# A change to a kernel

A Trainium2 kernel in Tile. Each change is traced through the code before it is run; then its result is given, and at the end why.

## The inputs

From the reference program:

~~~python
kernel_name = 'mk_gnn_resnorm_d4_gnn_r8_2e389d'
~~~

The reference program's inputs, by name, type and shape:

~~~text
x: float32 [12500, 32]
src: int32 [200000]
dst: int32 [200000]
edge_attr_10: float32 [200000, 10]
edge_attr_3: float32 [200000, 3]
edge_attr_5: float32 [200000, 5]
edge_weight: float32 [200000]
edge_weight1: float32 [200000, 1]
L0_gnn_W: float32 [6, 8, 8]
L1_gnn_lambda_max: float32 [1]
L1_gnn_cheb_W: float32 [96, 32]
L1_gnn_cheb_b: float32 [32]
L1_gnn_gat_W_src: float32 [32, 32]
L1_gnn_gat_b_src: float32 [32]
L1_gnn_gat_W_dst: float32 [32, 32]
L1_gnn_gat_b_dst: float32 [32]
L1_gnn_gat_attn: float32 [1, 32]
L2_gnn_W1: float32 [10, 16]
L2_gnn_W2: float32 [16, 896]
~~~

## The kernel

This version passes the check below. Parts that the changes do not touch are left out, as marked.

~~~python
# ... lines 1 to 5 stand in the diff
from concourse.bass import ds
from concourse.masks import make_identity
from concourse._compat import with_exitstack
F32 = mybir.dt.float32
I32 = mybir.dt.int32
I16 = mybir.dt.int16
BF16 = mybir.dt.bfloat16
AF = mybir.ActivationFunctionType
ALU = mybir.AluOpType
AX = mybir.AxisListType
PSUM = bass.MemoryType.PSUM
DRAM = bass.MemoryType.DRAM
PE = mybir.EngineType.PE
DVE = mybir.EngineType.DVE
P = 128
N, E, D, M = 12500, 200000, 32, 8
NB = -(-N // P)
NP = NB * P
TAIL = N - (NB - 1) * P
U, GT = 4, 4
C = U * GT
NTICK = -(-E // (C * P))
NT = NTICK * C
NG = NTICK * GT
# ... lines 30 to 35 stand in the diff
S3, S6, S10 = 1 / math.sqrt(3), 1 / math.sqrt(6), 1 / math.sqrt(10)
PW_S, PW_V = 0.17677669529663687, 0.25
INV_SQRT3, TANH_GAIN = 0.5773502691896258, 1.593
class Graph:
    def __init__(self, ctx, tc, a):
        nc = self.nc = tc.nc
        self.tc, self.a = tc, a
        const = ctx.enter_context(tc.tile_pool(name="const", bufs=1))
        self.ident = const.tile([P, P], F32, name="ident")
        make_identity(nc, self.ident)
        self.iota = const.tile([P, W * P], F32, name="iota")
        nc.gpsimd.iota(self.iota, pattern=[[1, W * P]], base=0, channel_multiplier=0,
                       allow_small_or_imprecise_dtypes=True)
        self.iotab = const.tile([P, W * P], BF16, name="iotab")
        nc.vector.tensor_copy(self.iotab, self.iota)
        self.pw = const.tile([P, W], F32, name="pw")
        nc.gpsimd.iota(self.pw, pattern=[[P, W]], base=0, channel_multiplier=1,
                       allow_small_or_imprecise_dtypes=True)
        self.dstf = const.tile([P, NG, U], F32, name="dstf")
        self.b0 = const.tile([P, NG], F32, name="b0")
        self.bcur = const.tile([P, NG], F32, name="bcur")
        self.bi = const.tile([1, NG], I32, name="bi")
        self.rel = const.tile([P, NG, U], F32, name="rel")
        self.relf = self.rel.rearrange("p g u -> p (g u)")
        rounds = const.tile([P, 1], I32, name="rounds")
        with tc.tile_pool(name="pre", bufs=1) as pre, \
                tc.tile_pool(name="preps", bufs=2, space=PSUM) as pps:
            dsti = pre.tile([P, NT], I32, name="dsti")
            nc.sync.dma_start(dsti, a["dst_col"])
            nc.vector.tensor_copy(self.dstf.rearrange("p g u -> p (g u)"), dsti)
            blk = pre.tile([P, NG, U], I32, name="blk")
            nc.vector.tensor_single_scalar(blk.rearrange("p g u -> p (g u)"), dsti, 7,
                                           op=ALU.arith_shift_right)
            mn = pre.tile([P, 2, NG], F32, name="mn")
            nc.vector.tensor_reduce(mn[:, 0, :], blk, AX.X, ALU.min)
            nc.vector.tensor_reduce(mn[:, 1, :], blk, AX.X, ALU.max)
            K = NG // 4
            mm = pre.tile([K, 8], F32, name="mm")
            for k in range(2):
                for c in range(4):
                    t = pps.tile([K, P], F32, name="t")
                    nc.tensor.transpose(t, mn[:, k, c * K:(c + 1) * K], self.ident)
                    nc.vector.tensor_reduce(mm[:, k * 4 + c:k * 4 + c + 1], t, AX.X,
                                            ALU.min if k == 0 else ALU.max)
            nc.vector.tensor_sub(mm[:, 4:8], mm[:, 4:8], mm[:, 0:4])
            span = pre.tile([P, NG], F32, name="span")
            for k, o in ((0, self.b0), (1, span)):
                bc = pps.tile([P, NG], F32, name="bc")
                for c in range(4):
                    nc.tensor.matmul(bc[:, c * K:(c + 1) * K],
                                     mm[:, k * 4 + c:k * 4 + c + 1].to_broadcast([K, P]),
                                     self.ident[:K, :K], start=True, stop=True)
                nc.vector.tensor_copy(o, bc)
            widest = pre.tile([P, 1], F32, name="widest")
            nc.vector.tensor_reduce(widest, span, AX.X, ALU.max)
# ... lines 91 to 96 stand in the diff
        nc, tc, a = self.nc, self.tc, self.a
        ng = len(gathers)
        iota = self.iota if dt is F32 else self.iotab
        width, tdt = gathers[0].shape[1], gathers[0].dtype
        nc.vector.tensor_copy(self.bcur, self.b0)
        with tc.tile_pool(name=f"{name}_pipe", bufs=1) as pool, \
                tc.tile_pool(name=f"{name}_oh", bufs=ohbufs) as ohp, tc.For_i(0, self.rounds, 1):
            nc.vector.tensor_copy(self.bi, self.bcur[0:1, :])
            nc.vector.scalar_tensor_tensor(
                self.rel, self.bcur[:, :, None].to_broadcast([P, NG, U]), -float(P), self.dstf,
                op0=ALU.mult, op1=ALU.add)
            if before is not None:
                before(self.bcur)
            nc.vector.tensor_scalar(self.bcur, self.bcur, float(W), float(NB), op0=ALU.add,
                                    op1=ALU.min)
            def load(pipe, s):
                idx = pipe.intermediate_tile([P, ng, C], I32, name="idx")
                nc.sync.dma_start(idx, a["ends"][ds(s, 1), :, 0:ng, :].rearrange("o p n c -> p (o n) c"))
                return idx
            def gather(pipe, s, idx):
                g = pipe.intermediate_tile([P, C, ng, width], tdt, name="g")
                for c in range(C):
                    for k, table in enumerate(gathers):
                        nc.gpsimd.indirect_dma_start(
                            out=g[:, c, k, :], out_offset=None, in_=table[:, :],
                            in_offset=bass.IndirectOffsetOnAxis(ap=idx[:, k, c:c + 1], axis=0))
                got = [g]
                for k, (shape, source) in enumerate(tiles):
                    t = pipe.intermediate_tile(shape, source(0).dtype, name=f"in{k}")
                    nc.sync.dma_start(t, source(s))
                    got.append(t)
                return tuple(got)
            def compute(pipe, s, got):
                g, *rest = got if isinstance(got, tuple) else (got,)
                def block(q):
                    return nc.values_load(self.bi[0:1, ds(s * GT + q, 1)], engines=engines,
                                          min_val=0, max_val=NB)
                def onehot(q):
                    oh = ohp.tile([P, U, W * P], dt, name="oh")
                    for u in range(U):
                        nc.vector.tensor_scalar(oh[:, u, :], iota,
                                                self.relf[:, ds(s * C + q * U + u, 1)], None,
                                                op0=ALU.is_equal)
                    return oh
                body(s, g, rest, block, onehot)
            tc.For_i_pipelined([load, gather, compute], 0, NTICK, 1, pool=pool, unroll=unroll,
                               staged_num_bufs=bufs)
    def add_to_nodes(self, psum, acc, b, oh, feat, width):
        nc = self.nc
        ps = psum.tile([P, W, width], F32, name="ps")
        for h in range(W):
            for u in range(U):
# ... lines 149 to 155 stand in the diff
        y3 = pool.tile([P, *outer, 3, n], BF16, name=f"{name}3")
    r = pool.tile([P, *outer, n], F32, name=f"{name}r")
    nc.scalar.copy(y3[:, :, 0, :], y)
    nc.vector.tensor_tensor(r, y, y3[:, :, 0, :], op=ALU.subtract)
    nc.scalar.copy(y3[:, :, 1, :], r)
    nc.vector.tensor_tensor(y3[:, :, 2, :], r, y3[:, :, 1, :], op=ALU.subtract)
    return y3
def layernorm(tc, x, add):
    nc = tc.nc
    with tc.tile_pool(name="ln", bufs=1) as pool:
        y = pool.tile([P, NB, D], F32, name="y")
        sq = pool.tile([P, NB, D], F32, name="sq")
        m = pool.tile([P, NB], F32, name="m")
        v = pool.tile([P, NB], F32, name="v")
        nc.vector.tensor_add(y, x, add)
        nc.vector.tensor_reduce(m, y, AX.X, ALU.add)
        nc.vector.tensor_scalar(m, m, -1.0 / D, None, op0=ALU.mult)
        nc.vector.tensor_tensor(y, y, m[:, :, None].to_broadcast([P, NB, D]), op=ALU.add)
        nc.scalar.activation(sq, y, AF.Square)
        nc.vector.tensor_reduce(v, sq, AX.X, ALU.add)
        nc.vector.tensor_scalar(v, v, 1.0 / D, EPS, op0=ALU.mult, op1=ALU.add)
        nc.scalar.activation(v, v, AF.Sqrt)
        nc.vector.reciprocal(v, v)
        nc.vector.tensor_tensor(x, y, v[:, :, None].to_broadcast([P, NB, D]), op=ALU.mult)
def store_table(nc, table, x):
    if len(x.shape) == 4:
        x = x.rearrange("p b k d -> p b (k d)")
    to = table.rearrange("(b p) d -> p b d", p=P)
    h = NB // 2
    nc.sync.dma_start(to[:, :h, :], x[:, :h, :])
    nc.scalar.dma_start(to[:, h:, :], x[:, h:, :])
@with_exitstack
def kernel_body(ctx: ExitStack, tc: tile.TileContext, a: dict, out: bass.AP):
    nc = tc.nc
    gr = Graph(ctx, tc, a)
    ident = gr.ident
    node = ctx.enter_context(tc.tile_pool(name="node", bufs=1))
    dram = ctx.enter_context(tc.tile_pool(name="tables", bufs=1, space=DRAM))
# ... lines 194 to 205 stand in the diff
    for lo, hi in ((0, half), (half, NB - 1)):
        nc.scalar.dma_start(x[:, lo:hi, :],
                            a["x"][lo * P:hi * P, :].rearrange("(b p) d -> p b d", p=P))
    nc.scalar.dma_start(x[:TAIL, NB - 1, :], a["x"][(NB - 1) * P:N, :])
    deg = node.tile([P, NB], F32, name="deg")
    dinv = node.tile([P, NB], F32, name="dinv")
    with tc.tile_pool(name="l0a", bufs=1) as outer:
        acc = outer.tile([P, NB, D + 1], F32, name="acc")
        with tc.tile_pool(name="l0", bufs=1) as one, tc.tile_pool(name="l0w", bufs=2) as work:
            accT = one.tile([F0, NBW * P], F32, name="accT")
            nc.vector.memset(accT, 0.0)
            wbig = one.tile([F0, D + 1], F32, name="wbig")
            nc.sync.dma_start(wbig, a["w0"])
            wsc = one.tile([F0, 1], F32, name="wsc")
# ... lines 220 to 226 stand in the diff
                    f0 = gx[:, :, 0:M]
                    f1 = gx[:, :, M:].rearrange("p c (m j) -> p c j m", j=3)
                    s1 = work.tile([P, C, 5], F32, name="s1")
                    nc.scalar.copy(s1[:, :, 0:3], sh[:, :, 1:4])
                    nc.scalar.copy(s1[:, :, 3:5], sh[:, :, 1:3])
                    fx = work.tile([P, C, 5, M], F32, name="fx")
                    nc.scalar.copy(fx[:, :, 0:3, :], f1)
                    nc.scalar.copy(fx[:, :, 3:5, :], f1[:, :, 0:2, :])
                    nc.gpsimd.memset(ft[:, :, F0 - 1:F0], 1.0)
                    def prod(o, p0, p1):
                        nc.vector.tensor_tensor(o, p0, p1, op=ALU.mult)
                    def cols(t, lo, n):
                        return t[:, :, lo:lo + n][:, :, :, None].to_broadcast([P, C, n, M])
                    def view(lo):
                        return ft[:, :, lo:lo + 3 * M].rearrange("p c (k m) -> p c k m", m=M)
                    prod(ft[:, :, 0:D], gx, sh[:, :, 0:1].to_broadcast([P, C, D]))
                    prod(view(32), f0[:, :, None, :].to_broadcast([P, C, 3, M]), cols(s1, 0, 3))
                    t3 = work.tile([P, C, M, 3], F32, name="t3")
                    prod(t3.rearrange("p c m j -> p c j m"), fx[:, :, 0:3, :], cols(s1, 0, 3))
                    nc.vector.tensor_reduce(ft[:, :, 56:64], t3, AX.X, ALU.add)
                    ta = work.tile([P, C, 3, M], F32, name="ta")
                    tb = work.tile([P, C, 3, M], F32, name="tb")
                    prod(ta, fx[:, :, 2:5, :], cols(s1, 1, 3))
                    prod(tb, fx[:, :, 1:4, :], cols(s1, 2, 3))
                    nc.vector.tensor_tensor(view(64), ta, tb, op=ALU.subtract)
                    a9 = work.tile([P, C, 9], F32, name="a9")
                    for lo, step, k in ((1, 2, 1), (2, 4, 0), (5, 2, 3)):
                        nc.scalar.copy(a9[:, :, lo:lo + step + 1:step],
                                       sh[:, :, 4 + k:5 + k].to_broadcast([P, C, 2]))
                    nc.scalar.mul(a9[:, :, 4:5], sh[:, :, 6:7], 2 * S3)
                    for at, op in ((0, ALU.subtract), (8, ALU.add)):
                        nc.vector.scalar_tensor_tensor(a9[:, :, at:at + 1], sh[:, :, 6:7], -S3,
                                                       sh[:, :, 8:9], op0=ALU.mult, op1=op)
                    tc_ = work.tile([P, C, 3, M], F32, name="tc")
                    for j in range(3):
                        o = (ta, tb, tc_)[j]
                        prod(o, fx[:, :, j:j + 1, :].to_broadcast([P, C, 3, M]), cols(a9, 3 * j, 3))
                    nc.vector.tensor_tensor(ta, ta, tb, op=ALU.add)
                    nc.vector.tensor_tensor(view(88), ta, tc_, op=ALU.add)
                    for q in range(GT):
                        b, oh = block(q), onehot(q)
                        ps = psum.tile([F0, W * P], F32, name="psT")
                        for u in range(U):
                            nc.tensor.matmul(ps, ft[:, q * U + u, :], oh[:, u, :], start=(u == 0),
                                             stop=(u == U - 1))
                        to = accT[:, ds(b * P, W * P)]
                        nc.vector.tensor_tensor(to, to, ps, op=ALU.add)
                gr.over_edges("l0", [a["x"]], [([P, C, 9], lambda s: a["sh"][ds(s, 1)].rearrange(
                    "o p c k -> p (o c) k"))], body, unroll=8)
            with tc.tile_pool(name="l0ps2", bufs=2, space=PSUM) as psum:
                per = 14
                for b in range(0, NB, per):
                    ps = psum.tile([P, per, D + 1], F32, name="pn")
                    for k in range(per):
                        nc.tensor.matmul(ps[:, k, :], accT[:, (b + k) * P:(b + k + 1) * P], wbig,
                                         start=True, stop=True)
                    nc.scalar.copy(acc[:, b:b + per, :], ps)
        nc.vector.tensor_scalar(deg, acc[:, :, D], 1.0, None, op0=ALU.max)
# ... lines 285 to 302 stand in the diff
        nc.sync.dma_start(wch, a["cheb_W"])
        wsd = one.tile([D, 2, D], F32, name="wsd")
        nc.sync.dma_start(wsd[:, 0, :], a["gat_W_src"])
        nc.sync.dma_start(wsd[:, 1, :], a["gat_W_dst"])
        bch = one.tile([P, D], F32, name="bch")
        nc.sync.dma_start(bch, a["cheb_b"][None, :].to_broadcast([P, D]))
        bsd = one.tile([P, 2, D], F32, name="bsd")
        nc.sync.dma_start(bsd[:, 0, :], a["gat_b_src"][None, :].to_broadcast([P, D]))
        nc.sync.dma_start(bsd[:, 1, :], a["gat_b_dst"][None, :].to_broadcast([P, D]))
        attn = one.tile([P, D], F32, name="attn")
        nc.sync.dma_start(attn, a["gat_attn"].to_broadcast([P, D]))
        lam = one.tile([P, 1], F32, name="lam")
        nc.sync.dma_start(lam, a["lambda_max"][None, :].to_broadcast([P, 1]))
        re = one.tile([P, 5], F32, name="re")
        nc.vector.reciprocal(re[:, 4:5], lam)
        nc.vector.tensor_scalar(re[:, 0:1], re[:, 4:5], -2.0, None, op0=ALU.mult)
        nc.vector.tensor_scalar(re[:, 1:2], re[:, 4:5], 2.0, -1.0, op0=ALU.mult, op1=ALU.add)
# ... lines 320 to 341 stand in the diff
                with tc.tile_pool(name=f"mm{layer}", bufs=3) as work, \
                        tc.tile_pool(name=f"mmps{layer}", bufs=2, space=PSUM) as psum:
                    for b in range(0, NB, 4):
                        n = min(4, NB - b)
                        pt = psum.tile([3 * D, 4, P], F32, name="pt")
                        for k in range(n):
                            nc.tensor.transpose(pt[:, k, :], X[:, b + k, :], ident)
                        xt = work.tile([3 * D, 4, P], F32, name="xt")
                        nc.scalar.copy(xt[:, :n, :], pt[:, :n, :])
                        po = psum.tile([P, 4, D], F32, name="po")
                        for k in range(n):
                            nc.tensor.matmul(po[:, k, :], xt[:, k, :], wch, start=True, stop=True)
                        nc.vector.tensor_tensor(h[:, b:b + n, :], po[:, :n, :],
                                                bch[:, None, :].to_broadcast([P, n, D]), op=ALU.add)
                    nc.vector.scalar_tensor_tensor(h, h, 0.01, h, op0=ALU.mult, op1=ALU.max)
        att = after.enter_context(tc.tile_pool(name="att", bufs=1))
        fd3 = att.tile([P, NBW, 3, D], BF16, name="fd3")
        nc.vector.memset(fd3[:, NB:, :, :], 0.0)
        with tc.tile_pool(name="gmm", bufs=3) as work, \
                tc.tile_pool(name="gmmps", bufs=2, space=PSUM) as psum:
            fs = work.tile([P, NB, D], F32, name="fs", bufs=1)
            fd = work.tile([P, NB, D], F32, name="fd", bufs=1)
            for b in range(0, NB, 4):
                n = min(4, NB - b)
                pt = psum.tile([D, 4, P], F32, name="pt")
                for k in range(n):
                    nc.tensor.transpose(pt[:, k, :], h[:, b + k, :], ident)
# ... lines 369 to 379 left out
        mx = att.tile([P, NBW], F32, name="mx")
        nc.vector.memset(mx, LOW)
        acc3 = att.tile([P, NBW, 3 * (D + 1)], F32, name="acc3")
# ... lines 383 to 388 left out
        with tc.tile_pool(name="selp", bufs=1) as sp:
# ... lines 390 to 393 left out
        with tc.tile_pool(name="gat", bufs=2) as work, \
                tc.tile_pool(name="gatpf", bufs=2, space=PSUM) as psf, \
                tc.tile_pool(name="gatpr", bufs=2, space=PSUM) as psr, \
                tc.tile_pool(name="gatpm", bufs=1, space=PSUM) as psm, \
                tc.tile_pool(name="gatps", bufs=2, space=PSUM) as psum:
# ... lines 399 to 402 left out
            def body(s, g, rest, block, onehot):
                row = rest[0]
# ... lines 405 to 409 left out
                for q in range(GT):
# ... lines 411 to 415 left out
                    ps = psf.tile([P, U, 3 * D], F32, name="pf")
# ... lines 417 to 430 left out
                l3 = split3(nc, work, "l", lg, (1, C))
                pt = psm.tile([3 * C, P], BF16, name="pt")
# ... lines 433 to 469 left out
                for q in range(GT):
                    oh = onehot(q)
                    ps = psum.tile([P, W, 3 * (D + 1)], F32, name="ps")
# ... lines 473 to 477 left out
                    for w in range(W):
                        to = acc3[:, ds(bs[q] + w, 1), :].rearrange("p o f -> p (o f)")
# ... lines 480 to 495 left out
    with tc.tile_pool(name="l2a", bufs=1) as outer:
        acc3 = outer.tile([P, NBW, 3 * D], F32, name="acc3")
        nc.vector.memset(acc3, 0.0)
        with tc.tile_pool(name="l2", bufs=1) as one:
# ... lines 500 to 502 left out
            R = P // U
# ... lines 504 to 507 left out
            with tc.tile_pool(name="w2p", bufs=1) as wp:
# ... lines 509 to 534 left out
            with tc.tile_pool(name="nv", bufs=1) as np_:
# ... lines 536 to 549 left out
            with tc.tile_pool(name="l2w", bufs=2) as work, tc.tile_pool(name="l2v", bufs=1) as work1, \
                    tc.tile_pool(name="l2pw", bufs=2, space=PSUM) as psw, \
                    tc.tile_pool(name="l2pt", bufs=1, space=PSUM) as pst, \
                    tc.tile_pool(name="l2pd", bufs=1, space=PSUM) as psd, \
                    tc.tile_pool(name="l2ps", bufs=2, space=PSUM) as psum:
                def body(s, g, rest, block, onehot):
                    row, emb = rest
# ... lines 557 to 559 left out
                    for q in range(GT):
# ... lines 561 to 564 left out
                        ps = psd.tile([P, U, 3 * D], F32, name="pd")
# ... lines 566 to 573 left out
                    ends = work1.tile([P, C, 2, D], F32, name="ends")
# ... lines 575 to 579 left out
                    xk = work.tile([P, C, 3, 2, M], F32, name="xk")
# ... lines 581 to 592 left out
                    pt = pst.tile([P, GT, P], F32, name="pt")
# ... lines 594 to 599 left out
                    pt = pst.tile([P, GT, P], F32, name="pt")
# ... lines 601 to 604 left out
                    pt = pst.tile([P, GT, P], F32, name="pt")
# ... lines 606 to 609 left out
                    for q in range(GT):
                        for v in range(0, U, 2):
                            pw = psw.tile([P, 2, 512], F32, name="pw")
                            for k in range(2):
                                rows = slice((v + k) * R, (v + k + 1) * R)
                                nc.tensor.matmul(pw[:, k, 0:384], zT[rows, q, :], wzf[rows, :],
                                                 start=True, stop=True)
                            for k in range(2):
                                rows = slice((v + k) * R, (v + k + 1) * R)
# ... lines 619 to 625 left out
                            for k in range(2):
                                c = q * U + v + k
                                nc.vector.tensor_tensor(
# ... lines 629 to 632 left out
                                    .to_broadcast([P, 3, 8, 16]), op=ALU.mult)
                            nc.vector.tensor_reduce(r[:, q * U + v:q * U + v + 2, :], p, AX.X, ALU.add)
# ... lines 635 to 638 left out
                    nc.vector.tensor_tensor(fv, r[:, :, 16:24, None].to_broadcast([P, C, M, 3]),
                                            n[:, :, None, :].to_broadcast([P, C, M, 3]), op=ALU.mult)
                    nc.vector.tensor_tensor(fv, fv, r[:, :, 24:48].rearrange("p c (k o) -> p c o k", k=3),
                                            op=ALU.add)
                    nc.vector.tensor_tensor(fv, fv, th[:, :, M:, None].to_broadcast([P, C, M, 3]),
                                            op=ALU.mult)
                    nc.scalar.copy(ft[:, :, 0:M], th[:, :, 0:M])
                    nc.vector.tensor_tensor(
                        ft, ft, norm[:, ds(s * C, C)][:, :, None].to_broadcast([P, C, D]), op=ALU.mult)
                    f3 = split3(nc, work1, "ft", ft, (C, D))
                    for q in range(GT):
                        gr.add_to_nodes(psum, acc3, bs[q], onehot(q),
                                        lambda u: f3[:, q * U + u].rearrange("p k d -> p (k d)"), 3 * D)
                gr.over_edges("l2", [tables[1]],
                              [([P, C * P], lambda s: row16[ds(s, 1), :].to_broadcast([P, C * P])),
                               ([U * 10, GT, P],
                                lambda s: a["emb"][ds(s, 1)].rearrange("o k q e -> k (o q) e"))],
                              body, engines=(DVE, PE), before=before, dt=BF16, unroll=4, bufs=2,
                              ohbufs=2)
        for k in (1, 2):
            nc.vector.tensor_tensor(acc3[:, :, 0:D], acc3[:, :, 0:D],
# ... lines 660 to 669 stand in the diff
    import numpy as np
    def edges(v, pad):
        v = np.asarray(v)
        return np.concatenate([v, np.full((EP - E, *v.shape[1:]), pad, v.dtype)])
    def columns(v):
        return np.ascontiguousarray(v.reshape(NT, P, *v.shape[1:]).swapaxes(0, 1))
    def ticks(v):
        return np.ascontiguousarray(v.reshape(NTICK, C, P, *v.shape[1:]).swapaxes(1, 2))
    src, dst = edges(i["src"], 0), edges(i["dst"], NP - 1)
    vec = edges(i["edge_attr_3"], 1)
    w = np.asarray(i["L0_gnn_W"])
    w0 = np.zeros((F0, D + 1), w.dtype)
    scale = np.ones((F0, 1), w.dtype)
# ... lines 683 to 689 left out
    scale[8:64] = S3
    scale[64:88] = S6
    scale[88:112] = S10
    w2 = np.asarray(i["L2_gnn_W2"]).reshape(16, 7, 16, 8)
    ch = math.sqrt(2.0) / math.sqrt(10.0) / math.sqrt(16.0)
    w2_scale = np.zeros((U, 2, 16, 3), w.dtype)
    w2_scale[:, 0, :, 0:2] = PW_S * ch
    w2_scale[:, 1, :, 0:2] = PW_S * INV_SQRT3 * math.sqrt(3.0) * ch
    w2_scale[:, 0, :, 2] = PW_V * INV_SQRT3 * math.sqrt(3.0) * ch
    w2_scale[:, 1, :, 2] = PW_V * math.sqrt(1.5) * ch
    w2_scale = w2_scale.reshape(P, 3)
    return {
# ... lines 702 to 708 stand in the diff
        "emb": np.ascontiguousarray(edges(i["edge_attr_10"], 0).reshape(NTICK, GT, U, P, 10)
                                    .transpose(0, 2, 4, 1, 3).reshape(NTICK, U * 10, GT, P)),
        "w0": w0,
        "w0_scale": scale,
        "lambda_max": np.ascontiguousarray(i["L1_gnn_lambda_max"]),
        "cheb_W": np.ascontiguousarray(i["L1_gnn_cheb_W"]),
        "cheb_b": np.ascontiguousarray(i["L1_gnn_cheb_b"]),
        "gat_W_src": np.ascontiguousarray(i["L1_gnn_gat_W_src"]),
        "gat_b_src": np.ascontiguousarray(i["L1_gnn_gat_b_src"]),
# ... lines 718 to 725 left out
def kernel(**inputs):
    import concourse.bacc as _bacc
    from concourse.bass_utils import run_bass_kernel_spmd as _run
# ... lines 729 to 738 left out
~~~

## The check

Each version is built for the chip and then run in the instruction-level simulator with its race detector on. The run must end, and the outputs must be finite and agree with the reference within bounds. A version can fail by a data race, a semaphore race, a deadlock, NaN or inf, wrong values, a read of memory that it has not written, or a refusal by the build. The simulator fills memory that was never written with NaN and refuses most reads of bytes that still belong to an earlier tile. Tile gives a tile its slot at its first write; tiles of one tag take their slots in the order in which the code first writes them, while other ready work may be reordered; a deadlock over slots is found when the kernel is built. The race detector takes semaphore waits and drains, with what follows from them, as order. Queue order serves between TensorE's matmuls and transposes, except in the row-tile case below; on another engine it does not order a compute instruction's write after an earlier compute instruction's read, whatever the distance. It also counts as data races, when nothing orders them, two engines on one PSUM bank and 32-partition quadrant, reads included; two matmuls from different row tiles of one tiling mode into one bank and quadrant; and two Pool instructions in which different Q7 cores both read or both write the same 16 partitions, the cores being counted from each operand's start partition. A wait on an engine's compute instruction covers its earlier compute instructions. Most reads of SBUF or PSUM bytes last written under another tensor's name are refused, padding included.

## Change 1, to the kernel above

~~~diff
--- before.py
+++ after.py
@@ -1,5 +1,5 @@
 import math
-from contextlib import ExitStack
+from contextlib import ExitStack, nullcontext
 import concourse.bass as bass
 import concourse.tile as tile
 from concourse import mybir
@@ -30,6 +30,9 @@
 EP = NT * P
 W = 2
 NBW = NB + W
+ST, DC, CH, PITCH, BF = 68, 6144, 3072, 13, 46
+KT = 17
+LA = 8
 LOW = -1.0e30
 EPS = 1e-5
 F0 = 113
@@ -91,6 +94,8 @@
             nc.vector.tensor_copy(rounds, widest)
             nc.vector.tensor_single_scalar(rounds, rounds, 1, op=ALU.arith_shift_right)
             nc.vector.tensor_scalar(rounds, rounds, 1.0, None, op0=ALU.add)
+        self.rounds_tile = const.tile([1, 1], F32, name="rounds_tile")
+        nc.vector.tensor_copy(self.rounds_tile, rounds[0:1, :])
         self.rounds = nc.values_load(rounds[0:1, 0:1], min_val=1, max_val=NB // W)
     def over_edges(self, name, gathers, tiles, body, engines=(DVE,), before=None, dt=F32, unroll=2,
                    ohbufs=3, bufs=None):
@@ -149,7 +154,145 @@
                 nc.tensor.matmul(ps[:, h, :], oh[:, u, h * P:(h + 1) * P], feat(u),
                                  start=(u == 0), stop=(u == U - 1))
         to = acc[:, ds(b, W), 0:width]
-        nc.vector.tensor_tensor(to, to, ps, op=ALU.add)
+        return nc.vector.tensor_tensor(to, to, ps, op=ALU.add)
+class Counts:
+    def __init__(self, ctx, tc, a, gr, dram):
+        self.nc, self.tc, self.a, self.gr = tc.nc, tc, a, gr
+        self.matrix = dram.tile([NP, 1 << PITCH], BF16, name="matrix")
+        self.keyrow = dram.tile([NTICK, C * P], F32, name="keyrow")
+        const = ctx.enter_context(tc.tile_pool(name="counts", bufs=1))
+        self.flag = const.tile([1, 1], F32, name="flag")
+        self.flagi = const.tile([1, 2], I32, name="flagi")
+    def order(self, row16):
+        nc, tc, a = self.nc, self.tc, self.a
+        with tc.tile_pool(name="row", bufs=1) as rp, \
+                tc.tile_pool(name="rowps", bufs=1, space=PSUM) as rps:
+            dst = rp.tile([NTICK, C, P], I32, name="dst")
+            nc.scalar.dma_start(dst.rearrange("s c e -> s (c e)"), a["dst_row"])
+            src = rp.tile([NTICK, C, P], I32, name="src")
+            nc.scalar.dma_start(src.rearrange("s c e -> s (c e)"), a["src_row"])
+            r16 = rp.tile([NTICK, C * P], I16, name="r16")
+            nc.vector.tensor_copy(r16, dst.rearrange("s c e -> s (c e)"))
+            nc.scalar.dma_start(row16[:, :], r16)
+            mn = rp.tile([NTICK, C], F32, name="mn")
+            mx = rp.tile([NTICK, C], F32, name="mx")
+            nc.vector.tensor_reduce(mn, dst, AX.X, ALU.min)
+            nc.vector.tensor_reduce(mx, dst, AX.X, ALU.max)
+            gm = rp.tile([NTICK, GT], F32, name="gm")
+            nc.vector.tensor_reduce(gm, mn.rearrange("s (q u) -> s q u", u=U), AX.X, ALU.min)
+            gi = rp.tile([NTICK, GT], I32, name="gi")
+            nc.vector.tensor_copy(gi, gm)
+            nc.vector.tensor_single_scalar(gi, gi, 7, op=ALU.arith_shift_right)
+            nc.vector.tensor_scalar(gm, gi, float(P), None, op0=ALU.mult)
+            key = rp.tile([NTICK, GT, U * P], F32, name="key")
+            nc.vector.tensor_tensor(key, dst.rearrange("s (q u) e -> s q (u e)", u=U),
+                                    gm[:, :, None].to_broadcast([NTICK, GT, U * P]), op=ALU.subtract)
+            nc.vector.scalar_tensor_tensor(key, src.rearrange("s (q u) e -> s q (u e)", u=U),
+                                           float(W * P), key, op0=ALU.mult, op1=ALU.add)
+            nc.scalar.dma_start(self.keyrow[:, :], key.rearrange("s q e -> s (q e)"))
+            nx = rp.tile([NTICK, C], F32, name="nx")
+            nc.vector.memset(nx, 1.0e9)
+            nc.sync.dma_start(nx[0:NTICK - 1, :], mn[1:NTICK, :])
+            early = rp.tile([NTICK, 2], F32, name="early")
+            nc.gpsimd.iota(early[:, 0:1], pattern=[[0, 1]], base=0, channel_multiplier=1,
+                           allow_small_or_imprecise_dtypes=True)
+            nc.vector.tensor_scalar(early[:, 1:2], early[:, 0:1], float(ST), None, op0=ALU.is_ge)
+            nc.vector.tensor_scalar(early[:, 0:1], early[:, 0:1], float(ST), None, op0=ALU.is_lt)
+            bad = rp.tile([NTICK, 4, C], F32, name="bad")
+            nc.vector.tensor_tensor(bad[:, 0, 0:C - 1], mx[:, 0:C - 1], mn[:, 1:C], op=ALU.is_gt)
+            nc.vector.tensor_tensor(bad[:, 0, C - 1:C], mx[:, C - 1:C], nx[:, 0:1], op=ALU.is_gt)
+            nc.vector.tensor_tensor(bad[:, 1, :], mx, nx, op=ALU.is_ge)
+            nc.vector.tensor_scalar(bad[:, 1, :], bad[:, 1, :], early[:, 0:1], None, op0=ALU.mult)
+            nc.vector.tensor_scalar(bad[:, 2, :], mx, float(DC), early[:, 0:1], op0=ALU.is_ge,
+                                    op1=ALU.mult)
+            nc.vector.tensor_scalar(bad[:, 3, :], mn, float(BF * P), early[:, 1:2], op0=ALU.is_lt,
+                                    op1=ALU.mult)
+            sums = rp.tile([NTICK, 1], F32, name="sums")
+            nc.vector.tensor_reduce(sums, bad.rearrange("s k c -> s (k c)"), AX.X, ALU.add)
+            one = rp.tile([NTICK, 1], F32, name="one")
+            nc.vector.memset(one, 1.0)
+            ps = rps.tile([1, 1], F32, name="ps")
+            nc.tensor.matmul(ps, sums, one, start=True, stop=True)
+            nc.vector.tensor_tensor(self.flag, self.gr.rounds_tile, ps, op=ALU.add)
+            nc.vector.tensor_scalar(self.flag, self.flag, 1.0, None, op0=ALU.is_equal)
+            nc.vector.tensor_copy(self.flagi[:, 0:1], self.flag)
+    def clear(self, s, zero):
+        self.nc.scalar.dma_start(self.matrix[ds(s * P, P), 0:DC], zero)
+    def build(self):
+        nc, tc, a, gr = self.nc, self.tc, self.a, self.gr
+        with tc.tile_pool(name="cnt", bufs=1) as one, tc.tile_pool(name="cntw", bufs=2) as work, \
+                tc.tile_pool(name="cntps", bufs=1, space=PSUM) as psum:
+            val = one.tile([P, C, ST], BF16, name="val")
+            nc.vector.memset(val, 0.0)
+            with tc.If(nc.values_load(self.flagi[0:1, 0:1], min_val=0, max_val=1) > 0):
+                src = one.tile([P, NT], I32, name="src")
+                nc.sync.dma_start(src, a["src_col"])
+                dst = one.tile([P, NT], I32, name="dst")
+                nc.scalar.dma_start(dst, a["dst_col"])
+                key = one.tile([P, NT], F32, name="key")
+                nc.vector.scalar_tensor_tensor(
+                    key.rearrange("p (g u) -> p g u", u=U), gr.b0[:, :, None].to_broadcast([P, NG, U]),
+                    -float(P), gr.dstf, op0=ALU.mult, op1=ALU.add)
+                nc.vector.scalar_tensor_tensor(key, src, float(W * P), key, op0=ALU.mult, op1=ALU.add)
+                nc.vector.tensor_single_scalar(src, src, PITCH, op=ALU.logical_shift_left)
+                nc.vector.tensor_tensor(src, src, dst, op=ALU.bitwise_or)
+                spare = one.tile([P, 1], I32, name="spare")
+                nc.gpsimd.iota(spare, pattern=[[0, 1]], base=(NP - 1) << PITCH, channel_multiplier=1)
+                wgt = one.tile([P, P], F32, name="wgt")
+                nc.gpsimd.iota(wgt, pattern=[[1, P]], base=0, channel_multiplier=-1,
+                               allow_small_or_imprecise_dtypes=True)
+                nc.vector.tensor_scalar(wgt, wgt, 0.0, 255.0, op0=ALU.is_lt, op1=ALU.mult)
+                wgtb = one.tile([P, P], BF16, name="wgtb")
+                nc.vector.tensor_scalar(wgtb, wgt, 1.0, None, op0=ALU.add)
+                idx = one.tile([P, C, ST], I32, name="idx")
+                flat = self.matrix.rearrange("n (d o) -> (n d) o", o=1)
+                last = []
+                for c in range(C):
+                    now = []
+                    for s in range(0, ST, KT):
+                        row = work.tile([P, KT, P], F32, name="row")
+                        nc.sync.dma_start(row, self.keyrow.rearrange("s (c e) -> s c e", e=P)
+                                          [s:s + KT, c, :][None].to_broadcast([P, KT, P]))
+                        own = key.rearrange("p (s c) -> p s c", c=C)[:, s:s + KT, c:c + 1]
+                        eq = work.tile([P, KT, P], BF16, name="eq")
+                        nc.vector.tensor_tensor(eq, row, own.to_broadcast([P, KT, P]), op=ALU.is_equal)
+                        nc.vector.tensor_tensor(eq, eq, wgtb[:, None, :].to_broadcast([P, KT, P]),
+                                                op=ALU.mult)
+                        n = work.tile([P, KT], F32, name="n")
+                        nc.vector.tensor_reduce(n, eq, AX.X, ALU.add)
+                        nc.vector.scalar_tensor_tensor(val[:, c, s:s + KT], n, 256.0, n, op0=ALU.is_lt,
+                                                       op1=ALU.mult)
+                        first = work.tile([P, KT], I32, name="first")
+                        nc.vector.tensor_scalar(first, n, 256.0, None, op0=ALU.is_lt)
+                        to = idx[:, c, s:s + KT]
+                        nc.vector.tensor_copy(to, spare.to_broadcast([P, KT]))
+                        nc.vector.copy_predicated(
+                            to, first, src.rearrange("p (s c) -> p c s", c=C)[:, c, s:s + KT])
+                        for j in range(s, s + KT):
+                            i = nc.gpsimd.indirect_dma_start(
+                                out=flat, out_offset=bass.IndirectOffsetOnAxis(
+                                    ap=idx[:, c, j:j + 1], axis=0),
+                                in_=val[:, c, j:j + 1], in_offset=None, compute_op=ALU.add).ins
+                            tc.stamp_issue_order_token(i, "counts")
+                            tc.declare_no_dep(i, group=f"counts{c}", reason="other places")
+                            tc.add_to_no_dep_group(f"counts{c}", i)
+                            if not now:
+                                for e in last:
+                                    tc.add_manual_dep(i, e.name, mybir.DependencyInfo(
+                                        mybir.DependencyClass.Sync, mybir.DependencyReason.DATA),
+                                        reason="a node's edges may be in the next tile")
+                            now.append(i)
+                    last = now
+            most = one.tile([P, 1], F32, name="most")
+            nc.vector.tensor_reduce(most, val.rearrange("p c s -> p (c s)"), AX.X, ALU.max)
+            ps = psum.tile([1, P], F32, name="ps")
+            nc.tensor.transpose(ps, most, gr.ident)
+            m = one.tile([1, 1], F32, name="m")
+            nc.vector.tensor_reduce(m, ps, AX.X, ALU.max)
+            nc.vector.tensor_scalar(m, m, 16.0, None, op0=ALU.is_le)
+            nc.vector.tensor_tensor(self.flag, self.flag, m, op=ALU.mult)
+            nc.vector.tensor_copy(self.flagi[:, 1:2], self.flag)
+            self.good = nc.values_load(self.flagi[0:1, 1:2], min_val=0, max_val=1)
 def split3(nc, pool, name, y, shape, y3=None):
     *outer, n = shape
     if y3 is None:
@@ -194,12 +337,8 @@
     tables = [dram.tile([NP, D], F32, name=f"table{k}") for k in range(2)]
     tables3 = [dram.tile([NP, 3 * D], BF16, name=f"table3_{k}") for k in range(5)]
     row16 = dram.tile([NTICK, C * P], I16, name="row16")
-    with tc.tile_pool(name="row", bufs=1) as rp:
-        r32 = rp.tile([NTICK, C * P], I32, name="r32")
-        nc.scalar.dma_start(r32, a["dst_row"])
-        r16 = rp.tile([NTICK, C * P], I16, name="r16")
-        nc.vector.tensor_copy(r16, r32)
-        nc.scalar.dma_start(row16[:, :], r16)
+    counts = Counts(ctx, tc, a, gr, dram)
+    counts.order(row16)
     x = node.tile([P, NB, D], F32, name="x")
     nc.vector.memset(x[:, NB - 1, :], 0.0)
     half = NB // 2
@@ -220,7 +359,10 @@
             nc.sync.dma_start(wsc, a["w0_scale"])
             nc.vector.tensor_scalar(wbig, wbig, wsc, None, op0=ALU.mult)
             with tc.tile_pool(name="l0ps", bufs=4, space=PSUM) as psum:
+                zero = one.tile([P, DC], BF16, name="zero")
+                nc.vector.memset(zero, 0.0)
                 def body(s, g, rest, block, onehot):
+                    counts.clear(s, zero)
                     sh = rest[0]
                     ft = work.tile([P, C, F0], F32, name="ft")
                     gx = g[:, :, 0, :]
@@ -285,18 +427,92 @@
         nc.scalar.activation(dinv, deg, AF.Sqrt)
         nc.vector.reciprocal(dinv, dinv)
         layernorm(tc, x, acc[:, :, 0:D])
-    def sums(name, table, acc3):
-        with tc.tile_pool(name=f"{name}ps", bufs=4, space=PSUM) as psum:
-            def body(s, g, rest, block, onehot):
-                for q in range(GT):
-                    gr.add_to_nodes(psum, acc3, block(q), onehot(q),
-                                    lambda u: g[:, q * U + u, 0, :], 3 * D)
-            nc.vector.memset(acc3, 0.0)
-            gr.over_edges(name, [table], [], body, dt=BF16, unroll=8)
-        for k in (1, 2):
-            nc.vector.tensor_tensor(acc3[:, :, 0:D], acc3[:, :, 0:D],
-                                    acc3[:, :, k * D:(k + 1) * D], op=ALU.add)
-        return acc3[:, 0:NB, 0:D]
+    counts.build()
+    stack = node.tile([3 * D, D], F32, name="stack")
+    nc.vector.tensor_tensor(stack, ident[:3 * D, 0:D], ident[:3 * D, D:2 * D], op=ALU.add)
+    nc.vector.tensor_tensor(stack, stack, ident[:3 * D, 2 * D:3 * D], op=ALU.add)
+    def sums(name, table, y3, t):
+        with tc.If(counts.good > 0) as way:
+            with tc.tile_pool(name=f"{name}f", bufs=1) as one, \
+                    tc.tile_pool(name=f"{name}g", bufs=4) as rows, \
+                    tc.tile_pool(name=f"{name}m", bufs=4) as mats, \
+                    tc.tile_pool(name=f"{name}o", bufs=3) as ohp, \
+                    tc.tile_pool(name=f"{name}d", bufs=1, space=PSUM) as psd, \
+                    tc.tile_pool(name=f"{name}p", bufs=2, space=PSUM) as psum:
+                src = one.tile([P, (NTICK - ST) * C], I32, name="src")
+                nc.sync.dma_start(src, a["src_col"][:, ST * C:])
+                nc.vector.tensor_copy(gr.bi, gr.b0[0:1, :])
+                nc.vector.scalar_tensor_tensor(
+                    gr.rel, gr.b0[:, :, None].to_broadcast([P, NG, U]), -float(P), gr.dstf,
+                    op0=ALU.mult, op1=ALU.add)
+                acc = one.tile([P, NBW - BF, 3 * D], F32, name="acc")
+                nc.vector.memset(acc, 0.0)
+                accT = one.tile([3 * D, CH], F32, name="accT")
+                y3f = y3.rearrange("p b k d -> p b (k d)")
+                nj = CH // 512
+                units = [(h, b) for h in range(DC // CH) for b in range(NB)]
+                banks = []
+                def dense(h, b):
+                    if b == 0:
+                        banks[:] = [psd.tile([3 * D, 512], F32, name=f"d{j}") for j in range(nj)]
+                    m = mats.tile([P, CH], BF16, name="m")
+                    (nc.sync, nc.scalar)[b % 2].dma_start(
+                        m, counts.matrix[b * P:(b + 1) * P, h * CH:(h + 1) * CH])
+                    for j in range(nj):
+                        nc.tensor.matmul(banks[j], y3f[:, b, :], m[:, j * 512:(j + 1) * 512],
+                                         start=(b == 0), stop=(b == NB - 1))
+                    if b < NB - 1:
+                        return
+                    for j in range(nj):
+                        nc.scalar.copy(accT[:, j * 512:(j + 1) * 512], banks[j])
+                    per = 12
+                    for k in range(0, CH // P, per):
+                        pt = psum.tile([P, per, D], F32, name="pt", tag="ps")
+                        for i in range(per):
+                            nc.tensor.matmul(pt[:, i, :], accT[:, (k + i) * P:(k + i + 1) * P], stack,
+                                             start=True, stop=True)
+                        nc.scalar.copy(t[:, h * (CH // P) + k:h * (CH // P) + k + per, :], pt)
+                done, ends = 0, []
+                for s in range(ST, NTICK):
+                    g = rows.tile([P, C, 3 * D], BF16, name="g")
+                    for c in range(C):
+                        at = (s - ST) * C + c
+                        nc.gpsimd.indirect_dma_start(
+                            out=g[:, c, :], out_offset=None, in_=table[:, :],
+                            in_offset=bass.IndirectOffsetOnAxis(ap=src[:, at:at + 1], axis=0))
+                    until = len(units) * (s - ST + 1) // (NTICK - ST)
+                    for u in units[done:until]:
+                        dense(*u)
+                    done = until
+                    for q in range(GT):
+                        k = s * GT + q
+                        with tc.issue_after(ends[-LA].ins) if len(ends) >= LA else nullcontext():
+                            b = nc.values_load(gr.bi[0:1, k:k + 1], engines=(DVE,), min_val=BF,
+                                               max_val=NB)
+                        oh = ohp.tile([P, U, W * P], BF16, name="oh")
+                        for u in range(U):
+                            nc.vector.tensor_scalar(oh[:, u, :], gr.iotab, gr.rel[:, k, u:u + 1], None,
+                                                    op0=ALU.is_equal)
+                        ends.append(gr.add_to_nodes(psum, acc, b - BF, oh,
+                                                    lambda u: g[:, q * U + u, :], 3 * D))
+                for k in (1, 2):
+                    nc.vector.tensor_tensor(acc[:, :, 0:D], acc[:, :, 0:D],
+                                            acc[:, :, k * D:(k + 1) * D], op=ALU.add)
+                e = DC // P
+                nc.vector.tensor_copy(t[:, e:, :], acc[:, e - BF:NB - BF, 0:D])
+                nc.vector.tensor_tensor(t[:, BF:e, :], t[:, BF:e, :], acc[:, 0:e - BF, 0:D], op=ALU.add)
+        with way.Else():
+            with tc.tile_pool(name=f"{name}s", bufs=1) as one, \
+                    tc.tile_pool(name=f"{name}ps", bufs=4, space=PSUM) as psum:
+                acc3 = one.tile([P, NBW, 3 * D], F32, name="acc3")
+                def body(s, g, rest, block, onehot):
+                    for q in range(GT):
+                        gr.add_to_nodes(psum, acc3, block(q), onehot(q),
+                                        lambda u: g[:, q * U + u, 0, :], 3 * D)
+                nc.vector.memset(acc3, 0.0)
+                gr.over_edges(name, [table], [], body, dt=BF16, unroll=4)
+                nc.vector.tensor_tensor(t, acc3[:, 0:NB, 0:D], acc3[:, 0:NB, D:2 * D], op=ALU.add)
+                nc.vector.tensor_tensor(t, t, acc3[:, 0:NB, 2 * D:], op=ALU.add)
     with tc.tile_pool(name="l1", bufs=1) as one, ExitStack() as after:
         h = one.tile([P, NB, D], F32, name="h")
         wch = one.tile([3 * D, D], F32, name="wch")
@@ -320,22 +536,22 @@
         nc.vector.tensor_scalar(re[:, 2:4], re[:, 0:2], 2.0, None, op0=ALU.mult)
         with tc.tile_pool(name="cheb", bufs=1) as cp:
             X = cp.tile([P, NB, 3 * D], F32, name="X")
-            y = cp.tile([P, NB, D], F32, name="y")
-            acc3 = cp.tile([P, NBW, 3 * D], F32, name="acc3")
+            t = cp.tile([P, NB, D], F32, name="t")
+            y3 = cp.tile([P, NB, 3, D], BF16, name="y3")
             dinv_b = dinv[:, :, None].to_broadcast([P, NB, D])
             for layer in range(2):
                 nc.scalar.copy(X[:, :, 0:D], x if layer == 0 else h)
                 for k in range(2):
                     xk = X[:, :, k * D:(k + 1) * D]
                     xn = X[:, :, (k + 1) * D:(k + 2) * D]
-                    nc.vector.tensor_tensor(y, xk, dinv_b, op=ALU.mult)
+                    nc.vector.tensor_tensor(t, xk, dinv_b, op=ALU.mult)
                     table = tables3[2 * layer + k]
                     with tc.tile_pool(name=f"sp{layer}{k}", bufs=1) as sp:
-                        store_table(nc, table, split3(nc, sp, "y", y, (NB, D)))
-                    t = sums(f"c{layer}{k}", table, acc3)
+                        store_table(nc, table, split3(nc, sp, "y", t, (NB, D), y3))
+                    sums(f"c{layer}{k}", table, y3, t)
                     nc.vector.tensor_tensor(t, t, dinv_b, op=ALU.mult)
-                    nc.scalar.activation(y, xk, AF.Copy, scale=re[:, 2 * k + 1:2 * k + 2])
-                    nc.vector.scalar_tensor_tensor(xn, t, re[:, 2 * k:2 * k + 1], y, op0=ALU.mult,
+                    nc.scalar.activation(xn, xk, AF.Copy, scale=re[:, 2 * k + 1:2 * k + 2])
+                    nc.vector.scalar_tensor_tensor(xn, t, re[:, 2 * k:2 * k + 1], xn, op0=ALU.mult,
                                                    op1=ALU.add)
                     if k == 1:
                         nc.vector.tensor_tensor(xn, xn, X[:, :, 0:D], op=ALU.subtract)
@@ -660,10 +876,12 @@
                                     acc3[:, :, k * D:(k + 1) * D], op=ALU.add)
         layernorm(tc, x, acc3[:, 0:NB, 0:D])
     with tc.tile_pool(name="l3s", bufs=1) as one:
-        acc3 = one.tile([P, NBW, 3 * D], F32, name="acc3")
+        t = one.tile([P, NB, D], F32, name="t")
+        y3 = one.tile([P, NB, 3, D], BF16, name="y3")
         with tc.tile_pool(name="sp3", bufs=1) as sp:
-            store_table(nc, tables3[4], split3(nc, sp, "y", x, (NB, D)))
-        layernorm(tc, x, sums("l3", tables3[4], acc3))
+            store_table(nc, tables3[4], split3(nc, sp, "y", x, (NB, D), y3))
+        sums("l3", tables3[4], y3, t)
+        layernorm(tc, x, t)
     nc.sync.dma_start(out[0:(NB - 1) * P, :].rearrange("(b p) d -> p b d", p=P), x[:, :NB - 1, :])
     nc.sync.dma_start(out[(NB - 1) * P:N, :], x[:TAIL, NB - 1, :])
 def _layout(i):
@@ -702,7 +920,9 @@
         "x": np.ascontiguousarray(i["x"]),
         "ends": np.ascontiguousarray(np.stack([ticks(src), ticks(dst)], 1).swapaxes(1, 2)),
         "dst_col": columns(dst),
+        "src_col": columns(src),
         "dst_row": dst.reshape(NTICK, C * P),
+        "src_row": src.reshape(NTICK, C * P),
         "sh": ticks(np.concatenate([edges(i["edge_weight1"], 0), vec, edges(i["edge_attr_5"], 0)], 1)),
         "vec_col": columns(vec),
         "norm_col": columns(edges(i["edge_weight"], 0)),
~~~

### Trace

1. Hunks in order.
- Import of `nullcontext`; constants ST=68, DC=6144, CH=3072, PITCH=13, BF=46, KT=17, LA=8.
- `rounds_tile` [1,1] copied from `rounds`.
- `add_to_nodes` returns its last instruction.
- New `Counts`: DRAM `matrix` [NP, 8192] bf16, `keyrow`, SBUF `flag`, `flagi`; methods `order`, `clear`, `build`.
- The `row16` block moves into `order`.
- l0 gets `zero` [P, 6144] bf16 and a `counts.clear(s, zero)` DMA per tick.
- `sums` becomes If/Else: dense matmuls plus gathered ticks 68..97, or the old loop with unroll 4; `stack` in `node`.
- cheb and l3s: `y`, `acc3` replaced by `t`, `y3`.
- `_layout` gains `src_col`, `src_row`.

2. Constants. NB = ceil(12500/128) = 98, NP = 12544, C = 16, NTICK = ceil(200000/2048) = 98, NT = 1568, NG = 392. `clear` writes rows `s*128..s*128+128` for s = 0..97, which equals NB, columns 0:6144. The dense read `matrix[b*P:(b+1)*P, h*CH:(h+1)*CH]`, h = 0, 1, b = 0..97, covers exactly those bytes. Columns 6144:8192 are never written; the scatter index is `src<<13 | dst`, with dst < DC forced by `bad[:, 2]`, and `spare` gives row 12543, columns 0..127. All indices land in cleared bytes; the largest, 12543·8192+127, fits int32.

3. The flag. `flag = rounds + sum(bad)`, then `is_equal 1.0`. If dst is sorted, tick 67 ends at edge 68·2048 = 139264, node about 139264/16 = 8704, which exceeds DC = 6144, so `bad[:, 2]` fires. With dst out of order from tile to tile, `bad[:, 0]` fires. With the degree uniform, then, flag = 0 and the Else path runs; a skewed sorted graph (ST and DC suggest one was tuned for) takes the fast path. The input generator is not printed, so both branches are traced. Both are built in any case.

4. `order`. `dst`, `src` [98,16,128] int32 are 8 KiB each, `key` 8 KiB, `r16` 4 KiB: small. `nx` is memset, then `nx[0:97] <- mn[1:98]` by an SBUF-to-SBUF DMA, which may shift partitions; Tile orders the write after the memset. `bad[:, 0]` is written in 0:15 and 15:16, rows 1..3 whole, before the reduce. `matmul(ps, sums, one)` has K = 98, output [1,1]. `tensor_tensor(flag, rounds_tile, ps)` takes one PSUM input, legal. Keys reach at most 12543·256+255 ≈ 3.2M, below 2^24, so exact when spans fit 256.

5. `values_load(self.flagi[0:1, 0:1])` reads column 0, written in `order`; column 1 is written at the end of `build` before `self.good`. `val` is memset before the If, so `most` reads written bytes on either branch. With flag 0, `m` = 1 and `flag*m` = 0.

6. `build` dedupe. Loop c = 0..15, s = 0, 17, 34, 51 covers ticks 0..67 since 4·17 = 68. `wgt[p, j] = j - p`, negative gives 255, plus 1: 256 for j < p, else 1. So n < 256 only for the first copy of a key in its tile, n being the count. Others go to `spare` with value 0, one column per partition, so indices are unique inside one DMA, as the Trainium skill's DMA: Bandwidth & Descriptors demands for scatters. The reduces write F32 `n`; `val` bf16 receives a multiply, no accumulation. The DMA accumulate is bf16 into bf16 on GpSimd, the only queue allowed to accumulate.

7. Do the 68 scatters of one column c race? `declare_no_dep(i, group=f"counts{c}")` removes the edges inside a group. Real entries differ, since `bad[:, 1]` demands mx[s,c] < mn[s+1,c]. But the `spare` entries of all 68 DMAs hit the same row 12543 columns, adding zero, whenever two ticks have a duplicate at the same partition p; duplicate (src, dst) pairs within 128 edges are rare on a uniform graph, more frequent on a skewed one. The same DMA page warns that unordered accumulates on the same bytes lose writes; zero added to zero loses nothing in value, yet a detector could flag it. How the detector treats an indirect destination and a declared no-dependency is not printed. Between groups: only the first DMA of column c gets manual Sync edges on `last`; later ones follow via `stamp_issue_order_token` on the Pool queue, whose wait holds the sequencer. `declare_no_dep` names only the own group, so Tile's own edges to earlier groups remain. This is a possible race on the fast path only.

8. Dense path. PSUM: `psd` holds 6 tags d0..d5 of [96,512] f32, one bank each; `psum` tag "ps" with bufs 2: `pt` 12·32·4 = 1536 B, `ps` 2·96·4 = 768 B, one bank each. Total 8 of 8 banks. Units: 196 over 30 ticks; `until` runs 6, 13, …, 196 at s = 97. Banks for h = 1 reallocate after the ACT copies of h = 0; `accT` rewrite is ordered by Tile. `pt` writes `t` blocks 0..23 and 24..47. `y3` is read, `t` overwritten after `split3` read it. A `pt` slot depends only on the ACT copy, a `ps` slot only on the DVE add; the `issue_after` edge points back eight adds, so no cycle appears. The PE group in `banks` stays open while `ps` groups start in other banks, so written-bits are untouched.

9. Tail. `acc` has 100−46 = 54 blocks; b ≥ 46 by `bad[:, 3]`, `b - BF` ≤ 52, `ds(.., 2)` ends at 54. e = 48: `t[:, 48:]` 50 blocks from `acc[:, 2:52]`; `t[:, 46:48] += acc[:, 0:2]`. All 98 blocks of `t` are written. `stack` [96,32] is the sum of three identity slices, folding the three bf16 parts; operands start on partition 0. `y3` pad rows of block 97 derive from the memset `x` and finite values.

10. SBUF in cheb, fast path, KiB: X 36.75, t 12.25, y3 18.4, h 12.25, x 12.25, const and small tiles about 21, src 1.9, acc 20.25, accT 12, g 4×3, m 4×6, oh 3×2: about 189 of 208. Else: acc3 37.5 plus pipe g 4×3 and oh 6: about 169; the peak stays per branch because each `with` closes. l0: accT 50, acc 12.6, zero 12, g 8×2, in0 4.5, work 2×about 16, oh 12, const and node 32: about 173, inside the limit.

11. cheb arithmetic. `xn = xk*re[2k+1]` on ACT, then `xn = t*re[2k] + xn` on DVE: the same formula as before, ordered by Tile. In Else, `t` = part 0 + part 1 + part 2, whole. `clear` repeats each round on the ACT queue inside a loop with a barrier at its back edge. `over_edges` nested in Else uses `For_i` inside a conditional; the Trainium skill does not say anything on that.

12. Weighing. Shapes, banks, space and first writes all close. The riskiest new access is the accumulate scatter into `matrix`; across columns it is closed by `add_manual_dep` on `last`, inside a column by `bad[:, 1]` for real entries, with the shared `spare` cells as the open point. Build refusal of nested control flow or register pressure is the next risk. No fault is certain on every schedule; the forecast is a pass.

Verdict before the run: it passes the check (chance of passing: 57 in 100).

### Result

The version failed with a data race.

~~~text
RaceCondition: Single-core race (core 0)
READ(matrix_164) without proper synchronization with prior op WRITE(matrix_164) that updates DMASW6_49 to 464, but this READ only waited on DMASW6_49 >= 448 since its last clear or decrement (2816 increments before that are not counted). Both are SDMA packets (numbered per (queue, engine) ring, over the whole run, in the order their producers registered them): prior is packet #1638 on SWDGE queue 0 (qPoolDynamic) engine 14; current is packet #1639 on SWDGE queue 0 (qPoolDynamic) engine 14: same ring (engine 14), but no packet from #1638 up to (not including) #1639 carries DMB, and a bit on the [cut]
Prior Instruction I-2433 :  PL DMACopy wait:S[DMASW6_49]>=448 out=[dt.bfloat16@matrix_164_set:[[1, 102760448], [1, 1]]] in=[dt.bfloat16@val_2124_set+71:[[1088, 128], [1, 1]], dt.int32@idx_2157_set+71:[[1088, 128], [1, 1]], R[Pool_last_index_2431]] queue=qPoolDynamic mode=Copy oob_is_err=True cce_op=AluOpType.add single_packet=False ant_dge_precooked=False  update:S[DMASW6_49]+=16
Current Instruction I-2436 :  PL DMACopy wait:S[DMASW7_49]>=448 out=[dt.bfloat16@matrix_164_set:[[1, 102760448], [1, 1]]] in=[dt.bfloat16@val_2124_set+72:[[1088, 128], [1, 1]], dt.int32@idx_2157_set+72:[[1088, 128], [1, 1]], R[Pool_last_index_2434]] queue=qPoolDynamic mode=Copy oob_is_err=True cce_op=AluOpType.add single_packet=False ant_dge_precooked=False  update:S[DMASW7_49]+=16
~~~

## Trying a fix

Step 7 found it. I-2433 and I-2436 use `idx` +71 and +72, column c = 1, j = 3 and 4, both in `counts1`. Their only common cells are `spare` ones; packet #1639 may read before #1638's write lands. Each tick needs spare cells of its own.

~~~diff
--- before.py
+++ after.py
@@ -237,6 +237,7 @@
                 nc.vector.tensor_single_scalar(src, src, PITCH, op=ALU.logical_shift_left)
                 nc.vector.tensor_tensor(src, src, dst, op=ALU.bitwise_or)
-                spare = one.tile([P, 1], I32, name="spare")
-                nc.gpsimd.iota(spare, pattern=[[0, 1]], base=(NP - 1) << PITCH, channel_multiplier=1)
+                spare = one.tile([P, ST], I32, name="spare")
+                nc.gpsimd.iota(spare, pattern=[[1 << (PITCH - 1), ST]], base=(NP - ST // 2) << PITCH,
+                               channel_multiplier=1)
                 wgt = one.tile([P, P], F32, name="wgt")
                 nc.gpsimd.iota(wgt, pattern=[[1, P]], base=0, channel_multiplier=-1,
@@ -266,5 +267,5 @@
                         nc.vector.tensor_scalar(first, n, 256.0, None, op0=ALU.is_lt)
                         to = idx[:, c, s:s + KT]
-                        nc.vector.tensor_copy(to, spare.to_broadcast([P, KT]))
+                        nc.vector.tensor_copy(to, spare[:, s:s + KT])
                         nc.vector.copy_predicated(
                             to, first, src.rearrange("p (s c) -> p c s", c=C)[:, c, s:s + KT])
~~~

Tick j now parks at row 12510 + j // 2, column 0 or 4096 plus p. Those rows lie above the last source 12499 and the columns below 6144, so the cells are cleared and no two ticks of a column meet. The tile costs 272 bytes per partition. What remains is the ordering between columns and the never-reached If path of `sums`, with its banks and queues, where a second fault may hide. Chance of passing: 66 in 100.

The patched version passed the check.

The run confirms that separate spare cells per tick end the reported race. Neighbouring scatters stay unordered within a column, and no wait is added. The price is 268 more bytes per partition in `spare`. Between columns the same cells return, and `add_manual_dep` on `last` is there to order them; no run tested that alone, nor shows which branch of `sums` ran. The patched version was not run on a chip.

## Why change 1 failed

The deciding rule is in the check, where semaphore waits and drains, with what follows from them, give order; the message shows no such order from the write of I-2433 to the read of I-2436. Within one ring a read after an earlier write is not ordered, which the Trainium skill's DMA: Bandwidth & Descriptors also states for an accumulate: nothing holds the bytes between its read and its write. Nothing protected these lines before the change, for `matrix` and its scatters came with it.

On a chip (not run) the spare entries add 0, from `is_lt` 256 times `n`, onto cleared cells, so a lost add changes nothing; only the checker objects.

The trace in hindsight. Step 7 found the overlap and left it as "a possible race on the fast path only". It leaned on duplicates being "rare on a uniform graph", but step 3 had shown that a uniform degree never enters this If; where the scatter runs, the destinations are in order from tile to tile and skewed. The dedupe itself and the test `m, m, 16.0 ... is_le` show that repeated pairs are provided for. The 68 DMAs of a column, with no dependency between them by declaration, shared 128 cells, and two neighbouring ticks with a repeat at the same partition are enough for a collision.

"How the detector treats an indirect destination and a declared no-dependency is not printed" is right about the indirect destination, but on the declared no-dependency the check decides: a declaration is neither a wait nor a drain, so it gives the detector no order, and nothing in the check exempts a write of zeros. "Tile's own edges to earlier groups remain" was assumed builder behaviour; the pass of the patched version does not test it alone. Step 12 then forecast a pass with the `spare` point still open.

To carry over. When `declare_no_dep` lifts the order between accumulating scatter DMAs, check every index they can write for overlap, including the dump cells for masked entries. A cell that two such DMAs share, with no wait or explicit drain to order them, is a race for the detector even when only zeros are added.
